# A change to a kernel

A Trainium2 kernel in raw Bass. Each change is traced through the code before it is run; then its result is given, and at the end why.

## The inputs

The reference program's inputs, by name, type and shape:

~~~text
L0_attn_x: float32 [2, 512, 256]
L0_attn_in_proj_w: float32 [10272, 256]
L0_attn_conv_w: float32 [6144, 1, 4]
L0_attn_conv_b: float32 [6144]
L0_attn_dt_bias: float32 [32]
L0_attn_A_log: float32 [32]
L0_attn_D: float32 [32]
L0_attn_norm_w: float32 [4096]
L0_attn_out_proj_w: float32 [256, 4096]
L0_ffn_expert_bias: float32 [8]
L0_ffn_gate_w: float32 [8, 256]
L0_ffn_w1: float32 [8, 128, 256]
L0_ffn_w2: float32 [8, 256, 128]
L0_ffn_w3: float32 [8, 128, 256]
L0_ffn_sw1: float32 [128, 256]
L0_ffn_sw2: float32 [256, 128]
L0_ffn_sw3: float32 [128, 256]
L0_c: float32 [2, 256]
L0_wmod: float32 [256, 1536]
L1_attn_Wq: float32 [128, 256]
L1_attn_Wk: float32 [128, 256]
L1_attn_Wv: float32 [256, 256]
L1_attn_Wo: float32 [256, 256]
L1_ffn_w_shared1: float32 [256, 176]
L1_ffn_w_shared2: float32 [176, 256]
L1_ffn_w1: float32 [8, 256, 176]
L1_ffn_w2: float32 [8, 176, 256]
L1_ffn_w_router: float32 [256, 8]
L1_c: float32 [2, 256]
L1_wmod: float32 [256, 1536]
~~~

## The kernel

This version passes the check below. Parts that the changes do not touch are left out, as marked.

~~~python
from contextlib import ExitStack
import concourse.bass as bass
from concourse import mybir
B, S, D = 2, 512, 256
T = B * S
P = 128
KT = D // P
NT = T // P
TB = S // P
H = 32
G = 8
NG = 8
HG = H // NG
LN_EPS = 1e-5
RMS_EPS = 1e-6
# ... lines 16 to 18 left out
FT = (E1, -(-E1 * HID1 // P))
SHARED = (1, 2)
RING = 4
K = 32
QG = 4
NQ = P // QG
OC = QG * 5
QB32 = 32
CQ = ((0, 0), (0, 1), (0, 2), (1, 0), (1, 1), (2, 0))
HS = 2 * QG
NS = P // HS
ROWS = len(CQ) * 2 * HS
# ... lines 31 to 33 left out
NEG = -3.0e38
# ... lines 35 to 37 left out
C_BLOCK = C_LOWER + E * E
C_IOTA = C_BLOCK + QG
CH = 8
PIECES = 3
def build_block(nc, io, stop=None):
# ... lines 43 to 46 left out
    with ctx:
        def sb(name, shape, dt=fp32):
            return ctx.enter_context(nc.sbuf_tensor(name, shape, dt))
        def sem(name):
            return ctx.enter_context(nc.semaphore(name))
        bank = [ctx.enter_context(nc.psum_tensor(f"bank{n}", [P, 512], fp32)) for n in range(8)]
        x_sb = sb("x_sb", [P, NT, D])
        acc = sb("acc", [P, NT, D])
        xT = sb("xT", [P, 4, S])
        hT = xT[:, :, :].rearrange("p (k c) s -> p k (c s)", k=KT)
        hTs = sb("hTs", [P, 2, KT, T], bf16)
        cst = sb("cst", [P, CST])
        ident, tri, ones = cst[:, 0:P], cst[:, P:2 * P], cst[:, 2 * P:3 * P]
        identb = sb("identb", [P, P], bf16)
        minusb = sb("minusb", [P, P], bf16)
# ... lines 62 to 68 left out
        stats = sb("stats", [P, NT, 6])
# ... lines 70 to 76 left out
        def sb(name, shape, dt=fp32):
            return scan.enter_context(nc.sbuf_tensor(name, shape, dt))
# ... lines 79 to 126 left out
        def sb(name, shape, dt=fp32):
            return later.enter_context(nc.sbuf_tensor(name, shape, dt))
# ... lines 129 to 145 left out
        uc = sb("uc", [P, 2, S])
# ... lines 147 to 152 stand in the diff
        wo = sb("wo", [P, KT, D])
        QP = B * PIECES * S
        qpr = sb("qpr", [P, QP + 2 * S])
        qp = qpr[:, 0:QP].bitcast(bf16).rearrange("p (b c s n) -> p b c s n", b=B, c=PIECES, s=2)
        qrest = qpr[:, QP:].rearrange("p (s n) -> p s n", s=2)
        qd = nc.dram_tensor("qd", (B, P, PIECES, 2, S), bf16, kind="Internal").ap()
        ksd = sb("ksd", [P, B + 2, S])
        ks, kd = ksd[:, 0:B], ksd[:, B:]
        wk = acc[:, :, :].rearrange("p t d -> p (t d)").rearrange("p (s n k) -> p s n k", s=2, n=2)
        hit = wk[:, :, 1, :]
        m8 = sb("m8", [P, 2, 2, 8])
        e8 = sb("e8", [P, 2, 8])
        ext = sb("ext", [P, B, 2])
        rk = hTs[:, 0].rearrange("p k t -> p (k t)").bitcast(fp32)[:, 0:2 * S].rearrange("p (a s) -> p a s", a=2)
        codes = sb("codes", [P, 2 * S])
        code = codes[:, 0:3 * S // 2].bitcast(bf16).rearrange("p (s n) -> p s n", s=3)
        cdT = codes[:, 3 * S // 2:].bitcast(bf16).rearrange("p (t h) -> p t h", t=TB)
        words = sb("words", [P, TB * PIECES * 2 * P])
        PV = words[:, :].bitcast(bf16).rearrange("p (t c w h) -> p t c w h", t=TB, c=PIECES, w=4)
# ... lines 172 to 180 stand in the diff
        Ex = sb("Ex", [P, 2, 4, S])
        O5 = sb("O5", [P, TB, P, 5])
        exf = Ex[:, 0].rearrange("p a b -> p (a b)")
        qr = Ex[:, 1].rearrange("p (b c) n -> p b c n", b=B)
# ... lines 185 to 189 left out
        pv1 = OH[:, TB - 1, 1].rearrange("p g h -> p (g h)").bitcast(fp32).rearrange("p (q n) -> p q n", q=4)
        def ends(n, words):
            return OHw[:, n:n + words]
        sums = (O5[:, :, :, :], ends(0, 5 * S).rearrange("p (t h c) -> p t h c", t=TB, c=5))
        v1 = hT[:, :, 0:S]
        qm = [hT[:, b, S:B * S].rearrange("p (t h) -> p t h", t=TB) for b in range(B)]
        nm, rden, att, attT, xo1 = ([], [], [], [], [])
# ... lines 197 to 203 left out
        other = ends(21 * S, S).rearrange("p (t h) -> p t h", t=TB)
# ... lines 205 to 237 left out
        QB, VB = (0, 1, 3, 4), (2, 5)
# ... lines 239 to 248 stand in the diff
        TILES = tuple([(b, pos) for b in range(B) for pos in range(FT[L])] for L in range(2))
        def last_tile(L, b):
            return max(m for m, (b0, _) in enumerate(TILES[L]) if b0 == b)
# ... lines 252 to 270 left out
        NWT = 11
        ROOT = 12
# ... lines 273 to 300 left out
        def _(sp):
# ... lines 302 to 361 left out
            def weight_rows(L, own_b):
                sp.wait_ge(q["cbT_done"], B * L + own_b + 1)
                own = slice(own_b * S, (own_b + 1) * S)
                sp.dma_start(cbd[L][:, own], room[L].cbT[:, own]).then_inc(q["d_cbd"], 16)
                sp.wait_ge(q["d_cbd"], 16 * (B * L + own_b + 1))
                for m in range(B * FT[L]):
                    b, pos, f = tile(L, m)
                    if b == own_b and pos >= SHARED[L]:
                        j = weighted(L, m) - 1
                        if j >= RING:
                            L0, m0 = weighted_tiles[j - RING]
                            if L0:
                                sp.wait_ge(q["fh_done"], hidden_tiles(1, m0))
                            else:
                                sp.wait_ge(q["fa_done"], j - RING + 1)
                        for e, p0, p1 in spans(L, f):
                            sp.dma_start(room[L].sS[p0:p1, j % RING, :], cbd[L, e, b * S:(b + 1) * S].partition_broadcast(p1 - p0))\
                                .then_inc(d_sw[j % RING], 16)
            rows = io["out"].rearrange("(t p) d -> p t d", p=P)
            def store(t0, t1):
                sp.dma_start(rows[:, t0:t1], x_sb[:, t0:t1, :]).then_inc(q["d_out"], 16)
            experts_load(0)
            sp.wait_ge(q["out_done"], TB * (N // HG))
# ... lines 385 to 395 stand in the diff
                    for sign in range(2):
                        row = (2 * m + sign) * HS
                        sp.dma_start(qst[row:row + HS, own, :],
                                     qd[b, :, piece, sign, :].rearrange("(g e) n -> e g n", e=HS)[:, own, :])\
                            .then_inc(d_qst[half], 16)
            for b in range(B):
                sp.wait_ge(q["a_qw"], b + 1)
# ... lines 403 to 409 stand in the diff
            for half in range(2):
                sp.wait_ge(q["a_PV"], NQ // 8 * (half + 1))
                query_rows(1, half)
# ... lines 413 to 415 left out
            sp.wait_ge(q["xf_done"], B + 1)
# ... lines 417 to 422 left out
        def _(pe):
# ... lines 424 to 445 left out
            def turned_rows(n, b, ft, out):
                pe.wait_ge(q["xh_done"], n * B + b + 1)
                for t in range(TB):
                    row = xh1[:, t, :] if n == 2 and b else acc[:, b * TB + t, :]
                    last = nc.tensor.transpose(out[:, t * P:(t + 1) * P], row[:, ft * P:(ft + 1) * P], ident)
                last.then_inc(q["tr_done"], 1)
# ... lines 452 to 692 left out
            def drain():
# ... lines 694 to 702 left out
                out_product(1, k, bank[DRAIN[1]])
# ... lines 704 to 709 stand in the diff
                def products(m):
# ... lines 711 to 717 left out
                    pe.wait_ge(q["fw_done"], (FT[0] if L else 0) + pos + 1)
# ... lines 719 to 733 left out
                def second_batch(m):
                    if m in (3, 4):
                        turned_rows(1, 1, m - 3, bank[1 + m])
                    if m == 5:
                        pe.wait_ge(q["hT_done"], 4 + 2 * KT)
# ... lines 739 to 744 stand in the diff
                        pe.wait_ge(q["a_attd"], 2)
                        for kt in range(KT):
                            turned_heads(1, kt, bank[(1, 3)[kt]]).then_inc(q["a_attT"], 1)
                    if m == 3:
                        for half in range(2):
                            pe.wait_ge(q["a_attc"], KT)
                            heads_out(1, half, bank[(1, 3)[half]]).then_inc(q["a_out"], 1)
# ... lines 752 to 778 left out
                for m in range(B * nf):
# ... lines 780 to 794 left out
# ... lines 795 to 848 stand in the diff
                    elif n < 2:
                        pe.wait_ge(q["a_b7c"], n) if n else pe.wait_ge(q["a_kt"], 8)
                        pe.wait_ge(q["a_att"], 1)
# ... lines 852 to 856 left out
                    elif n < 6:
                        pe.wait_ge(q["a_b7c"], 4) if n == 4 else pe.wait_ge(q["hT_done"], 13)
# ... lines 859 to 864 left out
# ... lines 865 to 902 stand in the diff
                    def spread(i, n):
                        j = 4 * n + i
                        c = NQ * b + j
# ... lines 906 to 958 left out
                    def turned_weights_of_keys(x):
# ... lines 960 to 962 left out
                        for e in range(NQ // 4):
                            own = KW[:, NQ // 4 * (x % 2) + e, :, :, :].rearrange("p m s h -> p (m s h)")
                            last = nc.tensor.transpose(cT_[0:ROWS, e * P:(e + 1) * P], own, identb[:])
                        last.then_inc(q["a_kwt"], 1)
# ... lines 967 to 973 stand in the diff
                    for side in range(2):
# ... lines 975 to 981 stand in the diff
# ... lines 982 to 1004 left out
        def _(act):
            act.wait_ge(q["d_c"], 16)
            nc.scalar.activation(sc[:], cT[:], ACT.Tanh, scale=0.5).then_inc(q["thc_done"], 1)
            def modulated(n, L, b, ft, rows):
                act.wait_ge(q["tr_done"], 4 * n + b * KT + ft + 1)
                nc.scalar.activation(hT[:, ft, b * S:(b + 1) * S], rows[:, :], ACT.Identity,
                                     bias=mods[:, L, 2 * (n % 2), ft, b:b + 1],
                                     scale=mods[:, L, 2 * (n % 2) + 1, ft, b:b + 1]).then_inc(q["hT_done"], 1)
# ... lines 1013 to 1192 left out
            for s in range(1, N + 2):
                scan_slot(s)
                if s == GATES[0] - 1:
                    act.wait_ge(q["c_bc"], 2 * B * G)
                    nc.scalar.activation(scb, sc[:, 0:KT * B].unsqueeze(2).to_broadcast([P, KT * B, P]), ACT.Copy)\
# ... lines 1198 to 1203 stand in the diff
                    act.wait_ge(q["rt_p"], b + 1)
                    nc.scalar.activation(room[L].pr[:, b * TB:(b + 1) * TB, :].rearrange("p t e -> p (t e)"), logits, ACT.Tanh,
                                         scale=0.5).then_inc(q["rt_act"], 1)
# ... lines 1207 to 1229 left out
                    act.wait_ge(q["fu"], tiles(L, m))
# ... lines 1231 to 1238 left out
                for m in range(B * nf):
                    hidden(m)
                    if L == 0 and m in (3, 4):
                        modulated(1, 0, 1, m - 3, bank[1 + m])
                    if L == 0 and m == 5:
# ... lines 1244 to 1249 stand in the diff
                        for kt in range(KT):
                            act.wait_ge(q["a_attT"], kt + 1)
                            nc.scalar.activation(attT[1][:, kt, :], bank[(1, 3)[kt]][:, :], ACT.Copy)\
# ... lines 1253 to 1260 left out
                    if L == 0 and m == 9:
                        act.wait_ge(q["out_done"], TB * (N // HG))
                        nc.scalar.activation(scb1, sc[:, KT * B:].unsqueeze(2).to_broadcast([P, KT * B, P]), ACT.Copy)\
# ... lines 1264 to 1335 stand in the diff
                        act.wait_ge(q["a_kwt"], 4 * b + x + 1)
                        nc.scalar.activation(KT_[:, NU * x:NU * (x + 1), :].rearrange("p e h -> p (e h)"),
                                             bank[TURNS[x]][:, :].bitcast(bf16)[0:ROWS, :], ACT.Copy)\
# ... lines 1339 to 1371 left out
        def _(dve):
            count = [0]
            def link(ins):
                count[0] += 1
                ins.then_inc(q["dve_seq"], 1)
                dve.wait_ge(q["dve_seq"], count[0])
# ... lines 1378 to 1381 left out
            def row_stats(b0, b1):
                for t in range(b0 * TB, b1 * TB):
                    last = nc.vector.bn_stats(stats[:, t, :], x_sb[:, t, :])
                link(last)
                row_spread(b0, b1)
            def row_spread(b0, b1):
                for t in range(b0 * TB, b1 * TB):
                    last = nc.vector.bn_aggr(mv[:, t, :], stats[:, t, :])
                link(last)
                part = slice(b0 * TB, b1 * TB)
                link(nc.vector.tensor_scalar(nwt[:, 2, part], mv[:, part, 1], LN_EPS, None, ALU.add))
# ... lines 1393 to 1410 left out
            def normal_rows(b0, b1, aside=None):
                for b in range(b0, b1):
                    for t in range(b * TB, (b + 1) * TB):
                        row = acc[:, t, :] if aside is None else aside[:, t - b0 * TB, :]
                        last = nc.vector.tensor_scalar(row, x_sb[:, t, :], mv[:, t, 0:1], rstd[:, t:t + 1],
                                                       ALU.subtract, ALU.mult)
                    last.then_inc(q["xh_done"], 1)
# ... lines 1418 to 1692 left out
            def joined_heads(b):
                hs = slice(P // 2, P)
                inverse(b, hs)
                for j in range(2):
                    last = nc.vector.copy_predicated(sums[b][:, :, hs, 2 + j],
                                                     qm[b][:, :, hs].bitcast(mybir.dt.uint32), sums[b][:, :, hs, j])
                link(last)
                for j in range(2):
# ... lines 1701 to 1706 stand in the diff
                    part = slice(b * TB, (b + 1) * TB)
# ... lines 1708 to 1769 left out
                def heads_ended(m):
# ... lines 1771 to 1787 left out
                        shares(1)
# ... lines 1789 to 1810 stand in the diff
                        dve.wait_ge(q["fh_done"], m - 1)
                    dve.wait_ge(q["fu"], tiles(0, m))
# ... lines 1813 to 1824 left out
                        dve.wait_ge(q["fu"], tiles(0, m))
# ... lines 1826 to 1833 left out
                def add_experts(b):
# ... lines 1835 to 1851 left out
                    dve.wait_ge(q["xf_done"], L * B + b + 1)
                for m in range(B * nf):
                    ahead = L == 0 and m + 1 < B * nf and tile(0, m + 1)[1] >= SHARED[0]
# ... lines 1855 to 1920 stand in the diff
                    if n < 2:
                        last = nc.vector.tensor_copy(attT[0][:, n, :], seventh)
# ... lines 1923 to 1935 stand in the diff
                    dve.wait_ge(q["a_cT"], b + 1)
                    nc.vector.tensor_copy(cdT.rearrange("p t h -> p (t h)"),
                                          bank[CB_[b]][:, :].bitcast(bf16)[:, 0:TB * P]).then_inc(q["a_cTc"], 1)
                    dve.wait_ge(q["a_cTc"], b + 1)
                def one_hots(b, side, k0, k1):
                    if b and side:
                        dve.wait_ge(q["a_pv"], 4 * (b + 1))
# ... lines 1943 to 2043 left out
        def _(pool):
# ... lines 2045 to 2113 left out
            for s in range(1, N + 2):
                scan_slot(s)
                if s == 1:
# ... lines 2117 to 2122 stand in the diff
                    f = (own + pos) % nf
# ... lines 2124 to 2148 left out
                for m in range(B * nf):
                    b, pos, _ = tile(L, m)
# ... lines 2151 to 2198 stand in the diff
            heads()
            low_halves(1, lambda: joined_heads(1))
def kernel(**inputs):
# ... lines 2202 to 2207 left out
    I, GN = H * P, G * P
# ... lines 2209 to 2247 left out
    wqk = np.stack([a("L1_attn_Wq").T, a("L1_attn_Wk").T]).reshape(2, KT, P, P).transpose(2, 0, 1, 3)
    wv = a("L1_attn_Wv").reshape(P, 2, D).transpose(2, 1, 0).reshape(KT, P, D).transpose(1, 0, 2)
# ... lines 2250 to 2262 left out
    io = {n: nc.dram_tensor(f"in_{n}", v.shape, mybir.dt.from_np(v.dtype), kind="ExternalInput").ap()
          for n, v in feeds.items()}
    io["out"] = nc.dram_tensor("out", (T, D), mybir.dt.float32, kind="ExternalOutput").ap()
# ... lines 2266 to 2268 left out
~~~

## The check

Each version is built for the chip and then run in the instruction-level simulator with its race detector on. The run must end, and the outputs must be finite and agree with the reference within bounds. A version can fail by a data race, a semaphore race, a deadlock, NaN or inf, wrong values, a read of memory that it has not written, or a refusal by the build. The simulator fills memory that was never written with NaN and refuses most reads of bytes that still belong to an earlier tile. The race detector takes semaphore waits and drains, with what follows from them, as order. Queue order serves between TensorE's matmuls and transposes, except in the row-tile case below; on another engine it does not order a compute instruction's write after an earlier compute instruction's read, whatever the distance. It also counts as data races, when nothing orders them, two engines on one PSUM bank and 32-partition quadrant, reads included; two matmuls from different row tiles of one tiling mode into one bank and quadrant; and two Pool instructions in which different Q7 cores both read or both write the same 16 partitions, the cores being counted from each operand's start partition. A wait on an engine's compute instruction covers its earlier compute instructions. Most reads of SBUF or PSUM bytes last written under another tensor's name are refused, padding included.

## Change 1, to the kernel above

~~~diff
--- before.py
+++ after.py
@@ -147,6 +147,7 @@
         later.close()
         def sb(name, shape, dt=fp32):
             return ctx.enter_context(nc.sbuf_tensor(name, shape, dt))
+        OH = sb("OH", [P, TB, 2, NQ, P], bf16)
         wqkv = sb("wqkv", [P, 2 * KT * P + KT * D])
         wqk = wqkv[:, 0:2 * KT * P].rearrange("p (m k n) -> p m k n", m=2, k=KT)
         wv = wqkv[:, 2 * KT * P:].rearrange("p (k n) -> p k n", k=KT)
@@ -172,9 +173,9 @@
         gat = sb("gat", [P, 2 * NQ, 2, QG])
         oc = sb("oc", [P, 2, S])
         qst = sb("qst", [ROWS, NS, S], bf16)
-        KT_ = sb("KT_", [ROWS, NQ, P], bf16)
+        ktv = sb("ktv", [P, 4 * S])
+        KT_ = ktv[0:ROWS, :].bitcast(bf16).rearrange("p (g n) -> p g n", n=P)
         sgn = sb("sgn", [P, S])
-        OH = sb("OH", [P, TB, 2, NQ, P], bf16)
         minus4 = sb("minus4", [P, QG])
         KW = sb("KW", [P, NQ // 2, len(CQ), 2, HS], bf16)
         VW = sb("VW", [P, NQ, QG, 5])
@@ -239,10 +240,11 @@
         DRAIN = (6, 7, 5, 4)
         OUT = ((6, 7), (4, 5))
         GB = (0, 4)
-        QA = (0, 7)
+        QA = (7, 7)
+        KA = (6, 1)
         TAKEN = (0, 3, 4, 1, 6, 7) + VB
         TURNS = (0, 3, 6, 7)
-        CB_ = (2, 7)
+        CB_ = (0, 7)
         GATES = (49, 51, 53)
         NU = NQ // 4
         ASIDE = ((4, 5), (2, 2.5, 3, 3.5, 6, 6.5, 8))
@@ -385,11 +387,10 @@
             weight_rows(0, 0)
             for kt in range(KT):
                 sp.dma_start(wm1[kt], io["wmod"][1, :, kt, :]).then_inc(q["d_wm"], 16)
-            weight_rows(0, 1)
-            sp.wait_ge(q["fu"], B * FT[0])
             sp.dma_start(wqk[:], io["wqk"]).then_inc(q["d_attn"], 16)
             sp.dma_start(wv[:], io["wv"]).then_inc(q["d_attn"], 16)
             sp.dma_start(wo[:], io["wo"]).then_inc(q["d_attn"], 16)
+            weight_rows(0, 1)
             def query_rows(b, half):
                 own = slice(NS // 2 * half, NS // 2 * (half + 1))
                 for m, (piece, _) in enumerate(CQ):
@@ -403,7 +404,6 @@
                 sp.dma_start(qd[b], qp[:, b]).then_inc(q["d_qd"], 16)
                 if b == 0:
                     sp.wait_ge(q["d_qd"], 16)
-                    sp.wait_ge(q["xf_done"], B)
                     for half in range(2):
                         query_rows(0, half)
             sp.wait_ge(q["d_qd"], 16 * B)
@@ -704,6 +704,28 @@
                 pe.wait_ge(q["yc_done"], N)
                 out_product(2, k, bank[DRAIN[2]])
             drain()
+            def keys_queries(b):
+                pe.wait_ge(q["hT_done"], 8 + KT * (b + 1))
+                hb = slice(b * S, (b + 1) * S)
+                for m in (1, 0):
+                    for kt in range(KT):
+                        last = nc.tensor.matmul(bank[(QA, KA)[m][b]][:, :], wqk[:, m, kt, :], hT[:, kt, hb],
+                                                start=kt == 0, stop=kt == KT - 1)
+                    last.then_inc(q["a_qk"], 1)
+            def values(b, half, out):
+                for t in range(2):
+                    tok = (b * TB + 2 * half + t) * P
+                    for kt in range(KT):
+                        last = nc.tensor.matmul(out[:, t * D:(t + 1) * D], hT[:, kt, tok:tok + P], wv[:, kt, :],
+                                                start=kt == 0 and t == 0, stop=kt == KT - 1,
+                                                skip_group_check=True)
+                return last
+            def turned_keys(b, m, out):
+                pe.wait_ge(q["a_kd"], 2 * b + m + 1)
+                for t in range(TB):
+                    last = nc.tensor.matmul(out[:, t * P:(t + 1) * P], kd[:, m, t * P:(t + 1) * P], ident,
+                                            is_transpose=True, start=t == 0, stop=True, skip_group_check=True)
+                return last
             def experts(L):
                 n0, nf = 2 * L + 1, FT[L]
                 w13n = 2 if L == 0 else 1
@@ -739,6 +761,23 @@
                         routes(0, 1, bank[4])
                     if m == 7:
                         turned_weights(0, 1, bank[5])
+                    if m == 12:
+                        for ft in range(KT):
+                            turned_rows(2, 0, ft, bank[6 + ft])
+                def heads_begun(m):
+                    if m == 12:
+                        pe.wait_ge(q["d_attn"], 48)
+                        keys_queries(0)
+                    if m == 13:
+                        pe.wait_ge(q["a_qkc"], 1)
+                        pe.wait_ge(q["a_qr"], 1)
+                        for half in range(2):
+                            last = values(0, half, bank[6 + half])
+                        last.then_inc(q["a_v"], 1)
+                    if m == 15:
+                        pe.wait_ge(q["a_pvs"], 2)
+                        for n in range(2):
+                            turned_keys(0, n, bank[6 + n]).then_inc(q["a_kT"], 1)
                 def heads_ended(m):
                     if m == 2:
                         pe.wait_ge(q["a_att"], 2)
@@ -795,54 +834,20 @@
                     if L and m == 0:
                         turned_weights(1, 0, bank[5])
                     rows_out(m)
+                    if L == 0:
+                        heads_begun(m)
             experts(0)
             def heads():
-                def keys_queries(b):
-                    pe.wait_ge(q["hT_done"], 8 + KT * (b + 1))
-                    hb = slice(b * S, (b + 1) * S)
-                    if b:
-                        pe.wait_ge(q["a_qkc"], 2 * b - 1)
-                    for m in (1, 0):
-                        for kt in range(KT):
-                            last = nc.tensor.matmul(bank[m or QA[b]][:, :], wqk[:, m, kt, :], hT[:, kt, hb],
-                                                    start=kt == 0, stop=kt == KT - 1)
-                        last.then_inc(q["a_qk"], 1)
-                def values(b, half, out):
-                    for t in range(2):
-                        tok = (b * TB + 2 * half + t) * P
-                        for kt in range(KT):
-                            last = nc.tensor.matmul(out[:, t * D:(t + 1) * D], hT[:, kt, tok:tok + P], wv[:, kt, :],
-                                                    start=kt == 0 and t == 0, stop=kt == KT - 1,
-                                                    skip_group_check=True)
-                    return last
-                def turned_keys(b, m, out):
-                    pe.wait_ge(q["a_kd"], 2 * b + m + 1)
-                    for t in range(TB):
-                        last = nc.tensor.matmul(out[:, t * P:(t + 1) * P], kd[:, m, t * P:(t + 1) * P], ident,
-                                                is_transpose=True, start=t == 0, stop=True, skip_group_check=True)
-                    return last
                 def turned_queries(b, out):
                     pe.wait_ge(q["a_qr"], b + 1)
                     for t in range(TB):
                         last = nc.tensor.transpose(out[:, t * P:(t + 1) * P], qr[:, b, 0, t * P:(t + 1) * P], ident)
                     return last
-                def less(out, words):
-                    return nc.tensor.matmul(out, minusb[:], words, start=False, stop=True, skip_group_check=True)
-                def less_piece(m, done):
-                    for n, qq in enumerate((2, 3, 0, 1)):
-                        pe.wait_ge(q[done], max(n + 1, 2))
-                        if qq < 2:
-                            last = less(bank[3 + qq][:, :].rearrange("p (t h) -> p t h", t=TB), PV[:, :, m, qq, :])
-                        else:
-                            for half in range(2):
-                                last = less(bank[5 + half][:, :].rearrange("p (t j h) -> p t j h", t=2, j=2)[:, :, qq - 2, :],
-                                            PV[:, 2 * half:2 * half + 2, m, qq, :])
-                        last.then_inc(q["a_p1"], 1)
                 def aside(b, n):
                     seventh = bank[7][:, :]
                     if b == 0:
                         if n:
-                            pe.wait_ge(q["a_pvs"], 2 + n)
+                            pe.wait_ge(q["a_pvs"], 6 + n)
                         else:
                             pe.wait_ge(q["a_kt"], 4)
                         last = turned_keys(1, n, seventh)
@@ -865,38 +870,24 @@
                 def turned_codes(b):
                     pe.wait_ge(q["a_code"], b + 1)
                     if b:
-                        pe.wait_ge(q["a_pvs"], 4)
+                        pe.wait_ge(q["a_pvs"], 8)
                     cT_ = bank[CB_[b]][:, :].bitcast(bf16)
                     for t in range(TB):
                         last = nc.tensor.transpose(cT_[:, t * P:(t + 1) * P], code[:, 2, t * P:(t + 1) * P], identb[:])
                     last.then_inc(q["a_cT"], 1)
                 for ft in range(KT):
-                    turned_rows(2, 0, ft, bank[ft])
-                pe.wait_ge(q["d_attn"], 48)
-                keys_queries(0)
-                pe.wait_ge(q["xf_done"], B)
-                for half in range(2):
-                    last = values(0, half, bank[5 + half])
-                last.then_inc(q["a_v"], 1)
-                for ft in range(KT):
                     turned_rows(2, 1, ft, bank[(2, 7)[ft]])
-                for m in range(2):
-                    turned_keys(0, m, bank[3 + m]).then_inc(q["a_kT"], 1)
                 keys_queries(1)
+                turned_codes(0)
                 pe.wait_ge(q["d_wm"], 32 + 16 * KT)
                 pe.wait_ge(q["scb_done"], 2)
                 pe.wait_ge(q["a_qkc"], 2)
                 for n in range(2):
                     gate_rows(lambda kt: wm1[kt], scb1, 3 * n + 2, bank[(2, 1)[n]])
-                less_piece(0, "a_p0")
                 pe.wait_ge(q["gm_done"], 4)
-                turned_codes(0)
-                less_piece(1, "a_p2")
-                pe.wait_ge(q["a_cTc"], 1)
                 for half in range(2):
                     last = values(1, half, bank[1 + half])
                 last.then_inc(q["a_v"], 1)
-                pe.wait_ge(q["a_pv"], 2)
                 for b in range(B):
                     turned_queries(b, bank[5 + b]).then_inc(q["a_qT"], 1)
                 for b in range(B):
@@ -967,7 +958,7 @@
                     pe.wait_ge(q["a_pv"], 4 * (b + 1))
                     pe.wait_ge(q["a_cTc"], b + 1)
                     if b:
-                        pe.wait_ge(q["a_pvs"], 4)
+                        pe.wait_ge(q["a_pvs"], 8)
                         pe.wait_ge(q["a_E"], NQ * b)
                         pe.wait_ge(q["a_oc"], NQ // 4 * b)
                         pe.wait_ge(q["a_O5"], NQ // 4 * b)
@@ -975,7 +966,7 @@
                         pe.wait_ge(q["a_oh"], 2 * b + side + 1)
                         for n in range(NQ // 4):
                             if b == 0 and side == 0 and TAKEN[n] == 1:
-                                pe.wait_ge(q["a_pvs"], 2)
+                                pe.wait_ge(q["a_pvs"], 6)
                             if b == 0 and side == 0 and TAKEN[n] == 6:
                                 pe.wait_ge(q["act_seq"], 3 + B)
                             for g4 in range(4):
@@ -1198,6 +1189,38 @@
                         .then_inc(q["scb_done"], 1)
                 if s - 1 in GATES[0:2]:
                     gate_copied(GATES.index(s - 1), bank[7])
+            def keys_queries(b):
+                act.wait_ge(q["a_qk"], 2 * b + 1)
+                nc.scalar.activation(ks[:, b, :], bank[KA[b]][:, :], ACT.Copy).then_inc(q["a_qkc"], 1)
+                act.wait_ge(q["a_qk"], 2 * b + 2)
+                for sign in range(2):
+                    nc.scalar.activation(qr[:, b, sign, :], bank[QA[b]][:, :], ACT.Relu, scale=1.0 - 2.0 * sign)
+                for sign in range(2):
+                    last = nc.scalar.activation(qp[:, b, 0, sign, :], bank[QA[b]][:, :], ACT.Relu,
+                                                scale=1.0 - 2.0 * sign)
+                last.then_inc(q["a_qr"], 1)
+            def shifted_keys(b):
+                for side in range(2):
+                    act.wait_ge(q["a_ext"], 2 * b + side + 1)
+                    if b:
+                        act.wait_ge(q["a_kT"], 2)
+                    nc.scalar.activation(kd[:, side, :], ks[:, b, :], ACT.Identity,
+                                         bias=ext[:, b, side:side + 1]).then_inc(q["a_kd"], 1)
+            def kept_values(row, qq, half, turned):
+                return nc.scalar.activation(
+                    row[:, half * 2 * P:(half + 1) * 2 * P].rearrange("p (t h) -> p t h", t=2),
+                    turned[:, :].rearrange("p (t j h) -> p t j h", t=2, j=2)[:, :, qq - 2, :], ACT.Copy)
+            def choice_starts(b):
+                if b:
+                    act.wait_ge(q["a_code"], b)
+                nc.scalar.activation(wk[:, 0, 0, ::-1], ks[:, b, :], ACT.Copy).then_inc(q["tk0"], 1)
+                nc.scalar.activation(wk[:, 1, 0, :], ks[:, b, :], ACT.Copy, scale=-1.0).then_inc(q["tk1"], 1)
+            def values_kept(b, out, banks):
+                act.wait_ge(q["a_v"], b + 1)
+                for qq in (2, 3):
+                    for half in range(2):
+                        last = kept_values(out[qq - 2], qq, half, banks[half])
+                    last.then_inc(q["a_pvs"], 1)
             def experts(L):
                 n0, nf = 2 * L + 1, FT[L]
                 def gate(b, logits):
@@ -1244,6 +1267,22 @@
                         gate(1, bank[4][:, 0:TB * E])
                     if L == 0 and m == 7:
                         keep_weights(1, bank[5])
+                    if L == 0 and m == 12:
+                        act.wait_ge(q["modb_done"], 2)
+                        for ft in range(KT):
+                            modulated(2, 1, 0, ft, bank[6 + ft])
+                    if L == 0 and m == 13:
+                        keys_queries(0)
+                        choice_starts(0)
+                    if L == 0 and m == 14:
+                        values_kept(0, (ktv[:, 2 * S:3 * S], ktv[:, 3 * S:]), bank[6:8])
+                    if L == 0 and m == 15:
+                        shifted_keys(0)
+                    if L == 0 and m == 17:
+                        for n in range(2):
+                            act.wait_ge(q["a_kT"], n + 1)
+                            nc.scalar.activation(ktv[:, n * S:(n + 1) * S], bank[6 + n][:, :], ACT.Copy)\
+                                .then_inc(q["a_pvs"], 1)
                     if L and m == 0:
                         keep_weights(0, bank[5])
                     if L and m == 2:
@@ -1264,72 +1303,20 @@
                             .then_inc(q["scb_done"], 1)
             experts(0)
             def heads():
-                act.wait_ge(q["modb_done"], 2)
-                for ft in range(KT):
-                    modulated(2, 1, 0, ft, bank[ft])
-                def keys_queries(b):
-                    act.wait_ge(q["a_qk"], 2 * b + 1)
-                    nc.scalar.activation(ks[:, b, :], bank[1][:, :], ACT.Copy).then_inc(q["a_qkc"], 1)
-                    act.wait_ge(q["a_qk"], 2 * b + 2)
-                    for sign in range(2):
-                        nc.scalar.activation(qr[:, b, sign, :], bank[QA[b]][:, :], ACT.Relu, scale=1.0 - 2.0 * sign)
-                    for sign in range(2):
-                        last = nc.scalar.activation(qp[:, b, 0, sign, :], bank[QA[b]][:, :], ACT.Relu,
-                                                    scale=1.0 - 2.0 * sign)
-                    last.then_inc(q["a_qr"], 1)
-                def first_words(m, done):
-                    for n, qq in enumerate((2, 3, 0, 1)):
-                        if m:
-                            act.wait_ge(q["a_p1"], 4 * (m - 1) + max(n + 1, 2))
-                        elif qq < 2:
-                            act.wait_ge(q["a_kT"], qq + 1)
-                        else:
-                            act.wait_ge(q["a_v"], 1)
-                        if qq < 2:
-                            last = nc.scalar.activation(PV[:, :, m, qq, :],
-                                                        bank[3 + qq][:, :].rearrange("p (t h) -> p t h", t=TB), ACT.Copy)
-                        else:
-                            for half in range(2):
-                                last = nc.scalar.activation(
-                                    PV[:, 2 * half:2 * half + 2, m, qq, :],
-                                    bank[5 + half][:, :].rearrange("p (t j h) -> p t j h", t=2, j=2)[:, :, qq - 2, :], ACT.Copy)
-                        last.then_inc(q[done], 1)
-                keys_queries(0)
-                def shifted_keys(b):
-                    for side in range(2):
-                        act.wait_ge(q["a_ext"], 2 * b + side + 1)
-                        if b:
-                            act.wait_ge(q["a_kT"], 2)
-                        nc.scalar.activation(kd[:, side, :], ks[:, b, :], ACT.Identity,
-                                             bias=ext[:, b, side:side + 1]).then_inc(q["a_kd"], 1)
-                def kept_values(row, qq, half, turned):
-                    return nc.scalar.activation(
-                        row[:, half * 2 * P:(half + 1) * 2 * P].rearrange("p (t h) -> p t h", t=2),
-                        turned[:, :].rearrange("p (t j h) -> p t j h", t=2, j=2)[:, :, qq - 2, :], ACT.Copy)
                 def aside(n):
                     act.wait_ge(q["a_b7"], n + 1)
                     nc.scalar.activation(pv1[:, n, :], bank[7][:, :], ACT.Copy).then_inc(q["a_pvs"], 1)
-                shifted_keys(0)
                 for ft in range(KT):
                     modulated(2, 1, 1, ft, bank[(2, 7)[ft]])
-                first_words(0, "a_p0")
                 keys_queries(1)
                 for n in range(2):
                     gate_copied(2 + n, bank[(2, 1)[n]])
-                first_words(1, "a_p2")
-                first_words(2, "a_pv")
-                act.wait_ge(q["a_v"], 2)
-                for qq in (2, 3):
-                    for half in range(2):
-                        last = kept_values(v1[:, qq - 2, :], qq, half, bank[1 + half])
-                    last.then_inc(q["a_pvs"], 1)
+                values_kept(1, (v1[:, 0, :], v1[:, 1, :]), bank[1:3])
                 for b in range(B):
                     act.wait_ge(q["a_qT"], b + 1)
                     nc.scalar.activation(qm[b].rearrange("p t h -> p (t h)"), bank[5 + b][:, :], ACT.Sign)\
                         .then_inc(q["act_seq"], 1)
-                act.wait_ge(q["a_code"], 1)
-                nc.scalar.activation(wk[:, 0, 0, ::-1], ks[:, 1, :], ACT.Copy).then_inc(q["tk0"], 1)
-                nc.scalar.activation(wk[:, 1, 0, :], ks[:, 1, :], ACT.Copy, scale=-1.0).then_inc(q["tk1"], 1)
+                choice_starts(1)
                 act.wait_ge(q["a_qw"], B)
                 for b in range(B):
                     def weights_of_keys(x):
@@ -1701,6 +1688,48 @@
                     last = nc.vector.tensor_tensor(att[b][:, :, hs, j], sums[b][:, :, hs, 2 + j], rden[b][:, :, hs],
                                                    ALU.mult)
                 last.then_inc(q["a_attd"], 1)
+            tk = (q["tk0"], q["tk1"])
+            TK = 4 + 2 * (K // 8)
+            def extremes(b):
+                for side in range(2):
+                    dve.wait_ge(tk[side], TK * b + 1)
+                    if b:
+                        dve.wait_ge(q["a_ext"], 2 * b)
+                    nc.vector.max(e8[:, side, :], wk[:, side, 0, :]).then_inc(q["a_e8"], 1)
+                for side in range(2):
+                    dve.wait_ge(q["a_e8"], 2 * b + side + 1)
+                    nc.vector.tensor_scalar(ext[:, b, side:side + 1], e8[:, side, 0:1],
+                                            2.0 * side - 1.0, None, ALU.mult).then_inc(q["a_ext"], 1)
+            def next_eight(b, r, par):
+                for side in range(2):
+                    dve.wait_ge(tk[side], TK * b + 2 * r + 1)
+                    nc.vector.max(m8[:, side, par, :], wk[:, side, par, :]).then_inc(tk[side], 1)
+            def strike_eight(b, r, par):
+                for side in range(2):
+                    dve.wait_ge(tk[side], TK * b + 2 * r + 2)
+                    nc.vector.match_replace(wk[:, side, 1 - par, :], m8[:, side, par, :],
+                                            wk[:, side, par, :], NEG).then_inc(tk[side], 1)
+            def choice_ends(b, part):
+                done = TK * b + 1 + 2 * (K // 8)
+                for side in range(2):
+                    dve.wait_ge(tk[side], done + part)
+                    if part == 0:
+                        ins = nc.vector.tensor_scalar(hit[:, side, :], wk[:, side, 0, :], NEG, None, ALU.is_equal)
+                    elif part == 1:
+                        ins = nc.vector.tensor_tensor_scan(rk[:, side, :], hit[:, side, :], hit[:, side, :], 0.0,
+                                                           ALU.add, ALU.max)
+                    else:
+                        ins = nc.vector.scalar_tensor_tensor(out=code[:, side, :], in0=rk[:, side, :],
+                                                             scalar=float(side * K), in1=hit[:, side, :],
+                                                             op0=ALU.add, op1=ALU.mult)
+                    ins.then_inc(tk[side], 1)
+                if part == 2:
+                    for side in range(2):
+                        dve.wait_ge(tk[side], TK * (b + 1))
+                    if b:
+                        dve.wait_ge(q["a_cT"], b)
+                    nc.vector.tensor_tensor(code[:, 2, :], code[:, 0, ::-1], code[:, 1, :], ALU.add)\
+                        .then_inc(q["a_code"], 1)
             def experts(L):
                 n0, nf = 2 * L + 1, FT[L]
                 def scores(b):
@@ -1789,22 +1818,21 @@
                     if m in (11, 12):
                         clamp_gates(1, 1, (m - 11,))
                 def first_batch(m):
-                    if m in (11, 12):
-                        for t in (2 * m - 22, 2 * m - 21):
-                            last = nc.vector.bn_stats(stats[:, t, :], x_sb[:, t, :])
-                        link(last)
+                    if m == 10:
+                        row_stats(0, 1)
+                        row_roots(0, 1)
+                    if m == 11:
+                        normal_rows(0, 1)
+                    if m == 12:
+                        nc.vector.memset(KW[:], 0.0)
+                        link(nc.vector.tensor_scalar(minus4[:], block4, -1.0, None, ALU.mult))
                     if m == 13:
-                        row_spread(0, 1)
-                    if 13 <= m < 17:
-                        row_roots(0, 1, *((0, 1), (1, 4), (4, 8), (8, NWT))[m - 13])
-                    if m == 17:
-                        normal_rows(0, 1)
-                    if m in (9, 10):
-                        if m == 9:
-                            nc.vector.memset(KW[:], 0.0)
-                            link(nc.vector.tensor_scalar(minus4[:], block4, -1.0, None, ALU.mult))
-                        else:
-                            link(nc.vector.tensor_copy(VW[:, :, :, 4], block4.unsqueeze(1).to_broadcast([P, NQ, QG])))
+                        link(nc.vector.tensor_copy(VW[:, :, :, 4], block4.unsqueeze(1).to_broadcast([P, NQ, QG])))
+                    if m == 14:
+                        extremes(0)
+                    if m > 13:
+                        next_eight(0, m - 14, m % 2)
+                        strike_eight(0, m - 14, m % 2)
                 def scaled(m):
                     j, par = weighted(0, m) - 1, m % 2
                     if m > 1:
@@ -1855,66 +1883,19 @@
                     shared = tile(L, m)[1] < SHARED[L]
                     if ahead and not shared:
                         scaled(m + 1)
-                    if L == 0:
-                        first_batch(m)
                     hidden(m)
                     if L == 0 and m == 0:
                         gated_rows(1)
                     if ahead and shared:
                         scaled(m + 1)
                     (heads_ended if L else second_batch)(m)
-                    if m == last_tile(L, 0) + 2:
+                    if m == last_tile(L, 0) + 1 + L:
                         add_experts(0)
+                    if L == 0:
+                        first_batch(m)
                 add_experts(1)
             experts(0)
             def heads():
-                row_stats(1, B)
-                tk = (q["tk0"], q["tk1"])
-                TK = 4 + 2 * (K // 8)
-                def choice_starts():
-                    dve.wait_ge(q["a_qkc"], 1)
-                    nc.vector.tensor_copy(wk[:, 0, 0, ::-1], ks[:, 0, :]).then_inc(tk[0], 1)
-                    nc.vector.tensor_scalar(wk[:, 1, 0, :], ks[:, 0, :], -1.0, None, ALU.mult).then_inc(tk[1], 1)
-                def extremes(b):
-                    for side in range(2):
-                        dve.wait_ge(tk[side], TK * b + 1)
-                        if b:
-                            dve.wait_ge(q["a_ext"], 2 * b)
-                        nc.vector.max(e8[:, side, :], wk[:, side, 0, :]).then_inc(q["a_e8"], 1)
-                    for side in range(2):
-                        dve.wait_ge(q["a_e8"], 2 * b + side + 1)
-                        nc.vector.tensor_scalar(ext[:, b, side:side + 1], e8[:, side, 0:1],
-                                                2.0 * side - 1.0, None, ALU.mult).then_inc(q["a_ext"], 1)
-                def next_eight(b, r, par):
-                    for side in range(2):
-                        dve.wait_ge(tk[side], TK * b + 2 * r + 1)
-                        nc.vector.max(m8[:, side, par, :], wk[:, side, par, :]).then_inc(tk[side], 1)
-                def strike_eight(b, r, par):
-                    for side in range(2):
-                        dve.wait_ge(tk[side], TK * b + 2 * r + 2)
-                        nc.vector.match_replace(wk[:, side, 1 - par, :], m8[:, side, par, :],
-                                                wk[:, side, par, :], NEG).then_inc(tk[side], 1)
-                def choice_ends(b, part):
-                    done = TK * b + 1 + 2 * (K // 8)
-                    for side in range(2):
-                        dve.wait_ge(tk[side], done + part)
-                        if part == 0:
-                            ins = nc.vector.tensor_scalar(hit[:, side, :], wk[:, side, 0, :], NEG, None, ALU.is_equal)
-                        elif part == 1:
-                            ins = nc.vector.tensor_tensor_scan(rk[:, side, :], hit[:, side, :], hit[:, side, :], 0.0,
-                                                               ALU.add, ALU.max)
-                        else:
-                            ins = nc.vector.scalar_tensor_tensor(out=code[:, side, :], in0=rk[:, side, :],
-                                                                 scalar=float(side * K), in1=hit[:, side, :],
-                                                                 op0=ALU.add, op1=ALU.mult)
-                        ins.then_inc(tk[side], 1)
-                    if part == 2:
-                        for side in range(2):
-                            dve.wait_ge(tk[side], TK * (b + 1))
-                        if b:
-                            dve.wait_ge(q["a_cT"], b)
-                        nc.vector.tensor_tensor(code[:, 2, :], code[:, 0, ::-1], code[:, 1, :], ALU.add)\
-                            .then_inc(q["a_code"], 1)
                 def aside(n):
                     dve.wait_ge(q["a_b7"], len(ASIDE[0]) + n + 1)
                     seventh = bank[7][:, :]
@@ -1923,13 +1904,9 @@
                     else:
                         last = gated_heads(0, n - 2, seventh)
                     last.then_inc(q["a_b7c"], 1)
-                choice_starts()
-                extremes(0)
+                row_stats(1, B)
                 row_roots(1, B)
                 normal_rows(1, B, xh1)
-                for r in range(K // 8):
-                    next_eight(0, r, r % 2)
-                    strike_eight(0, r, r % 2)
                 for part in range(3):
                     choice_ends(0, part)
                 def codes_taken(b):
@@ -2117,6 +2094,54 @@
                     mask(3)
                 if s in (1, 2):
                     low_rows(FIRST + 1 + s)
+            count = [0]
+            def then(ins):
+                count[0] += 1
+                ins.then_inc(q["pool_seq"], 1)
+                pool.wait_ge(q["pool_seq"], count[0])
+            def joined_heads(b):
+                pool.wait_ge(q["a_mask"], b + 1)
+                hs = slice(0, P // 2)
+                own, opposite = qm[b][:, :, hs], nm[b][:, :, hs]
+                then(nc.gpsimd.tensor_tensor(own, own, rden[b][:, :, hs], ALU.mult))
+                then(nc.gpsimd.tensor_tensor(opposite, rden[b][:, :, hs], own, ALU.subtract))
+                for j in range(2):
+                    nc.gpsimd.tensor_tensor(att[b][:, :, hs, j], sums[b][:, :, hs, j], own, ALU.mult)
+                    then(nc.gpsimd.tensor_tensor(other[:, :, hs], sums[b][:, :, hs, 2 + j], opposite, ALU.mult))
+                    last = nc.gpsimd.tensor_tensor(att[b][:, :, hs, j], att[b][:, :, hs, j], other[:, :, hs], ALU.add)
+                    if j == 0:
+                        then(last)
+                last.then_inc(q["a_att"], 1)
+            def query_words(b, step):
+                if step == 0:
+                    pool.wait_ge(q["a_qr"], b + 1)
+                    then(nc.gpsimd.tensor_tensor(qrest[:], qr[:, b], qp[:, b, 0], ALU.subtract))
+                elif step == 1:
+                    then(nc.gpsimd.tensor_copy(qp[:, b, 1], qrest[:]))
+                else:
+                    nc.gpsimd.tensor_tensor(qp[:, b, 2], qrest[:], qp[:, b, 1], ALU.subtract).then_inc(q["a_qw"], 1)
+                    pool.wait_ge(q["a_qw"], b + 1)
+            def pieces(b, n, step):
+                qq = (2, 3, 0, 1)[n]
+                if b:
+                    row = pv1[:, qq, :] if qq < 2 else v1[:, qq - 2, :]
+                else:
+                    row = ktv[:, qq * S:(qq + 1) * S]
+                words = row.rearrange("p (t h) -> p t h", t=TB)
+                done = 4 * b + n + 1
+                if step == 0:
+                    pool.wait_ge(q["a_pvs"], done)
+                    nc.gpsimd.tensor_copy(PV[:, :, 0, qq, :], words).then_inc(q["a_p0"], 1)
+                elif step == 1:
+                    pool.wait_ge(q["a_p0"], done)
+                    nc.gpsimd.tensor_tensor(words, words, PV[:, :, 0, qq, :], ALU.subtract).then_inc(q["a_p1"], 1)
+                elif step == 2:
+                    pool.wait_ge(q["a_p1"], done)
+                    nc.gpsimd.tensor_copy(PV[:, :, 1, qq, :], words).then_inc(q["a_p2"], 1)
+                else:
+                    pool.wait_ge(q["a_p2"], done)
+                    nc.gpsimd.tensor_tensor(PV[:, :, 2, qq, :], words, PV[:, :, 1, qq, :], ALU.subtract)\
+                        .then_inc(q["a_pv"], 1)
             def low_halves(L, between=None):
                 nf, own = FT[L], FT[L] - SHARED[L]
                 def input_rows(pos):
@@ -2151,48 +2176,23 @@
                     if b == 0:
                         output_rows(pos)
                     hidden_rows(m)
+                    if L == 0 and 13 <= m < 16:
+                        query_words(0, m - 13)
+                    if L == 0 and m > 15:
+                        for step in range(2):
+                            pieces(0, 0, 2 * (m - 16) + step)
                     if b == 0 and pos + 3 < nf:
                         input_rows(pos + 3)
-            count = [0]
-            def then(ins):
-                count[0] += 1
-                ins.then_inc(q["pool_seq"], 1)
-                pool.wait_ge(q["pool_seq"], count[0])
-            def joined_heads(b):
-                pool.wait_ge(q["a_mask"], b + 1)
-                hs = slice(0, P // 2)
-                own, opposite = qm[b][:, :, hs], nm[b][:, :, hs]
-                then(nc.gpsimd.tensor_tensor(own, own, rden[b][:, :, hs], ALU.mult))
-                then(nc.gpsimd.tensor_tensor(opposite, rden[b][:, :, hs], own, ALU.subtract))
-                for j in range(2):
-                    nc.gpsimd.tensor_tensor(att[b][:, :, hs, j], sums[b][:, :, hs, j], own, ALU.mult)
-                    then(nc.gpsimd.tensor_tensor(other[:, :, hs], sums[b][:, :, hs, 2 + j], opposite, ALU.mult))
-                    last = nc.gpsimd.tensor_tensor(att[b][:, :, hs, j], att[b][:, :, hs, j], other[:, :, hs], ALU.add)
-                    if j == 0:
-                        then(last)
-                last.then_inc(q["a_att"], 1)
             def heads():
-                def source(qq):
-                    return (pv1[:, qq, :] if qq < 2 else v1[:, qq - 2, :]).rearrange("p (t h) -> p t h", t=TB)
-                def piece(m, done, out, n, qq):
-                    pool.wait_ge(q[done], 4 + n + 1)
-                    return nc.gpsimd.tensor_tensor(source(qq) if out is None else out, source(qq), PV[:, :, m, qq, :],
-                                                   ALU.subtract)
-                def rounded(m, done, n, qq):
-                    pool.wait_ge(q[done], (0, 8)[m] + n + 1)
-                    return nc.gpsimd.tensor_copy(PV[:, :, m, qq, :], source(qq))
-                for b in range(B):
-                    pool.wait_ge(q["a_qr"], b + 1)
-                    then(nc.gpsimd.tensor_tensor(qrest[:], qr[:, b], qp[:, b, 0], ALU.subtract))
-                    then(nc.gpsimd.tensor_copy(qp[:, b, 1], qrest[:]))
-                    nc.gpsimd.tensor_tensor(qp[:, b, 2], qrest[:], qp[:, b, 1], ALU.subtract).then_inc(q["a_qw"], 1)
-                    pool.wait_ge(q["a_qw"], b + 1)
+                for n in range(1, 4):
+                    for step in range(4):
+                        pieces(0, n, step)
+                for step in range(3):
+                    query_words(1, step)
                 pool.wait_ge(q["a_vw"], NQ // 4)
-                for n, qq in enumerate((2, 3, 0, 1)):
-                    rounded(0, "a_pvs", n, qq).then_inc(q["a_p0"], 1)
-                    piece(0, "a_p0", None, n, qq).then_inc(q["a_p1"], 1)
-                    rounded(1, "a_p1", n, qq).then_inc(q["a_p2"], 1)
-                    piece(1, "a_p2", PV[:, :, 2, qq, :], n, qq).then_inc(q["a_pv"], 1)
+                for n in range(4):
+                    for step in range(4):
+                        pieces(1, n, step)
                 pool.wait_ge(q["act_seq"], 3 + B)
                 joined_heads(0)
             low_halves(0)
~~~

### Trace

1. Inventory, in diff order.
- Allocation: `OH` moves ahead of `wqkv`. `KT_` becomes a bf16 view of the new `ktv` [P, 2048] fp32.
- Constants: QA=(7,7), KA=(6,1), CB_=(0,7).
- SP: the wqk/wv/wo loads move before `weight_rows(0, 1)`. The waits `fu >= B*FT[0]` and `xf_done >= B` (before `query_rows(0)`) go.
- PE: `keys_queries`, `values` and `turned_keys` move out. `second_batch` gains m==12 (banks 6, 7). `heads_begun` runs at m 12, 13, 15 (banks 6, 7). `less_piece` goes, `a_pvs` thresholds rise by 4, `a_pv 2` goes.
- ACT: keys, starts, kept values, shifted keys and the copies into `ktv` run at m 13 to 17. `first_words` goes.
- DVE: layer-norm rows at m 10 and 11, the `KW` memset at 12, the `VW` copy at 13, extremes and the four rounds at m 14 to 17. `add_experts(0)` comes one trip earlier.
- Pool: `query_words` at m 13 to 15, `pieces` at 16 and 17 and in heads.

2. Trip counts. DVE runs round m-14 for every m > 13, and `TK = 4 + 2*(K//8)` = 12 wants exactly 4 rounds, so m ends at 17 and FT[0] = 9. Pool's `2*(m-16)+step` gives steps 0..3 at m = 16, 17, which agrees.

3. Space. OH is 4\*2\*32\*128\*2 = 65536 bytes, only moved. `ktv` is 8192 bytes and the old KT_ was 32\*128\*2 = 8192. Growth is zero. 2048 words bitcast to 4096 bf16 = 32\*128, so the view fits.

4. Can the early wqkv load and the early qst load hit live expert buffers? wqkv now begins 64 KiB past the start of the area freed by `later.close()`. The size of `later` is in left-out lines, so this stays undecided.

5. Are the `a_pvs` counts right? b=0: values give 1, 2 (m=14), keys give 3, 4 (m=17). b=1: values 5, 6, then the asides 7, 8. `pieces` waits 4b+n+1 with order (2, 3, 0, 1), which matches each producer. PE's 6+n with n=1 is 7, and 8 and 6 replace 4 and 2. All consistent.

6. Banks 6 and 7 at m=12. OUT[0] = (6, 7) holds batch 0's sums. DVE reads them in `add_experts(0)` at m = 8+1 = 9. `turned_rows(2, 0)` waits `xh_done >= 5`, incremented by `normal_rows(0, 1)` at m=11. `keys_queries(0)` waits `hT_done >= 10`, after ACT has read both transposes. K goes to bank 6, Q to bank 7. At m=13 PE waits `a_qkc` 1 and `a_qr` 1 before `values`, and at m=15 `a_pvs` 2 before `turned_keys`. Those lines close the reuse inside the loop.

7. Do the interlocks cycle? ACT m=12 needs PE's transposes. PE m=12 then needs ACT's `hT_done`. ACT m=13 needs `a_qk`. DVE m=14 needs ACT's `tk` 1. ACT m=15 needs `a_ext` 2. Each waits on work issued earlier in the other queue, so no cycle shows in the printed lines.

8. Now ACT at m=13. `keys_queries(0)` issues
`nc.scalar.activation(ks[:, b, :], bank[KA[b]]...).then_inc(q["a_qkc"], 1)`,
waits `a_qk >= 2`, issues four Relus, and then `choice_starts(0)` issues
`nc.scalar.activation(wk[:, 0, 0, ::-1], ks[:, b, :], ACT.Copy)`.
Does anything order the write of `ks[:, 0]` before this read? For b=0 the `if b:` wait is skipped. `a_qk` reaches 2 when PE finishes the Q product. PE waits only `hT_done` 10 ahead of both products and never `a_qkc` between them, so that value says nothing about the ACT copy. ACT waits nothing else. "The Trainium skill" (VectorE: DVE Perf Modes) says that a same-engine read after write is not made safe by the pipeline flush, with a stale ScalarE case measured as well, and that a semaphore is needed. It also says one intervening DVE op removes the stale read there, but between two compute instructions off TensorE the check takes only semaphore waits and drains, with what follows from them, as order. The old code had DVE wait `a_qkc >= 1` before its copy of `ks`; that line is removed with nothing in its place.

9. Is b=1 equally bare? ACT's `gate_copied(2+n)` must wait for PE's gate rows, and PE waits `a_qkc >= 2` before those, so ACT learns of the `ks[:, 1]` write through PE if that left-out helper waits on PE. That chain has no b=0 counterpart. `shifted_keys(0)` is fine: `a_ext` follows DVE's reads of wk, which follow `tk` increments by ACT instructions later than the `ks` copy.

10. Exit of the loop, bank 7. ACT at m=17, after `hidden(17)`, copies `bank[6 + n]` into `ktv`, reading bank 7 for n=1 and incrementing `a_pvs` to 4. PE's heads start with `turned_rows(2, 1, ft, bank[(2, 7)[ft]])`, whose only wait is `xh_done >= 6`, from DVE's `normal_rows(1, B, xh1)`. That DVE chain follows `add_experts(1)` and so `hidden(17)`, but printed lines show no wait on `a_pvs` or on any ACT instruction after `hidden(17)`. The row-root helper is partly left out. Only Pool waits `a_pvs` 4. PE's write of bank 7 can therefore meet ACT's read: a second unordered pair in one bank. Bank 6 is safe, since `keys_queries(1)` waits `hT_done` 12, incremented by ACT after those copies.

11. Remaining places. Bank 5 for `turned_queries(0)` follows `xh_done` 6 after `add_experts(1)`. `KT_` over `ktv`: PE waits `a_pv >= 4` in the side products before weights of keys are turned, so Pool has finished with `ktv`. `acc` under `wk`: words 1024..1535 are batch 1 rows 4 and 5, read by PE's `turned_rows(1, 1)` at m = 3, 4, before `a_qk`. `v1` over hT batch 0 is written after `a_v` 2, so after `values(0)`.

12. Weighing. Step 8 is met first, at m=13, and holds on every schedule because no wait covers the write of `ks[:, 0]`. Step 10 is later and of the same class. Counts, banks inside the loop and space close. The forecast is a data race, on `ks` first.

Verdict before the run: it fails with a data race (chance of passing: 7 in 100).

### Result

The version failed with a data race.

~~~text
RaceCondition: Single-core race (core 0)
READ(ksd) without proper synchronization with prior op WRITE(ksd) which is Activation instruction #1108, but this READ is only synchronized with Activation instructions through #1106.
Prior Instruction I-8766 : ACT Activation wait:S[a_qk]>=1 out=[dt.float32@ksd_set:[[2048, 128], [1, 512]]] in=[dt.float32@bank6_set:[[512, 128], [1, 512]], 0, 1, 0] func=ActivationFunctionType.Copy  update:S[a_qkc]++1
Current Instruction I-8772 : ACT Activation out=[dt.float32@acc_set+511:[[2048, 128], [-1, 512]]] in=[dt.float32@ksd_set:[[2048, 128], [1, 512]], 0, 1, 0] func=ActivationFunctionType.Copy  update:S[tk0]++1
~~~

## Trying a fix

Step 8 found this fault. I-8766 is the ACT copy of bank 6 into `ks[:, 0]`, raising `a_qkc`; I-8772 is the reversed copy raising `tk0`. ACT #1108 must be covered, but sync reaches only #1106. A wait on `a_qkc` supplies it. Step 10's bank 7 pair needs `a_pvs` 4 on PE.

~~~diff
--- before.py
+++ after.py
@@ -876,4 +876,5 @@
                         last = nc.tensor.transpose(cT_[:, t * P:(t + 1) * P], code[:, 2, t * P:(t + 1) * P], identb[:])
                     last.then_inc(q["a_cT"], 1)
+                pe.wait_ge(q["a_pvs"], 4)
                 for ft in range(KT):
                     turned_rows(2, 1, ft, bank[(2, 7)[ft]])
@@ -1214,4 +1215,5 @@
                 if b:
                     act.wait_ge(q["a_code"], b)
+                act.wait_ge(q["a_qkc"], b + 1)
                 nc.scalar.activation(wk[:, 0, 0, ::-1], ks[:, b, :], ACT.Copy).then_inc(q["tk0"], 1)
                 nc.scalar.activation(wk[:, 1, 0, :], ks[:, b, :], ACT.Copy, scale=-1.0).then_inc(q["tk1"], 1)
~~~

`a_qkc` reaches b + 1 from the very copy that writes `ks[:, b]`, issued earlier on ACT, so both starts are covered. `a_pvs` reaches 4 once ACT has read banks 6 and 7 at m = 17; that needs only `a_kT` 2 from PE's m = 15, so neither wait can close a cycle. No bytes or counts change. The main risk is a hidden overlap of the early head buffers with expert buffers from `later`, or a hazard in left-out lines. Chance of passing: 72 in 100.

The patched version passed the check.

The pass confirms that the race on `ks[:, 0]` is gone; the patched version was not run on a chip. The first wait cures it. The `a_pvs` wait was not tested alone, so its need is unproven. It also holds back the bank 2 transposes, which do not touch bank 7. The forecast's "needs only `a_kT` 2" is false: ACT's `values_kept(0, ...)` first waits `a_v >= 1`, and `hidden` waits too.

## Why change 1 failed

The rule comes from the check: on ScalarE, only semaphore waits and drains, with what follows from them, count as order. In the passing kernel DVE made the first copies into `wk` behind `dve.wait_ge(q["a_qkc"], 1)`; the change moved that read to ACT and dropped the wait.

Chip harm is unclear. The VectorE page measured stale same-engine reads, a ScalarE accumulator case included. It also says that one intervening DVE op removed them. Four activations intervene here, and neither version was run on a chip.

The trace in hindsight. The forecast was right, and step 8 decided it with the exact pair of the message.

One detail there is false: "PE waits only `hT_done` 10". `heads_begun` also waits `d_attn >= 48`, which says nothing about the ACT copy into `ks[:, 0]`.

Step 9 rested on the left-out `gate_copied`. Printed lines close b=1: PE waits `a_qkc >= 2` before `values(1)`, and ACT's `values_kept(1)` waits `a_v >= 2`. So the added wait in `choice_starts` is needed for b=0 alone.

Step 10's second race is neither confirmed nor refuted: the message reports only the `ks` pair, and part of its chain (`row_roots`) is left out. The patched version guards bank 7 with `pe.wait_ge(q["a_pvs"], 4)`.

Step 4 stayed open on left-out lines. The failing result does not settle it, but the patched version keeps the same allocation and both early loads and passed, so they broke nothing there that the check could see.

To carry over. When a read moves from another engine onto the engine that wrote the data, check that the consumer's old wait moved with it, or that another wait or drain covers the write. A wait on a third engine's semaphore orders the pair only if the instruction that raises it is itself ordered after the write.
